# A change to a kernel

A Trainium2 kernel in Tile for eight cores. Each change is traced through the code before it is run; then its result is given, and at the end why.

## The inputs

From the reference program:

~~~python
kernel_name = 'mk_flamingo_gated_d1_seqx_r4_610644'
~~~

The reference program's inputs, by name, type and shape, before any split over the cores:

~~~text
x: bfloat16 [1, 2048, 256]
ctx_1024: bfloat16 [1, 1601, 256]
g_xattn: bfloat16 [1]
g_ffn: bfloat16 [1]
L0_xattn_Wq: bfloat16 [256, 32]
L0_xattn_bq: bfloat16 [32]
L0_xattn_Wk: bfloat16 [256, 32]
L0_xattn_bk: bfloat16 [32]
L0_xattn_Wv: bfloat16 [256, 32]
L0_xattn_bv: bfloat16 [32]
L0_xattn_Wo: bfloat16 [32, 256]
L0_xattn_bo: bfloat16 [256]
L0_ffn_router_w: bfloat16 [256, 8]
L0_ffn_router_b: bfloat16 [8]
L0_ffn_w1: bfloat16 [8, 256, 1024]
L0_ffn_b1: bfloat16 [8, 1024]
L0_ffn_w2: bfloat16 [8, 1024, 256]
L0_ffn_b2: bfloat16 [8, 256]
~~~

## The kernel

This version passes the check below.

~~~python
import concourse.bass as bass
import concourse.tile as tile
from concourse import mybir
from concourse.masks import make_identity
from concourse.kernels.custom_comms.mesh import tile_mesh_allgather_device, tile_mesh_alltoall_device
F32 = mybir.dt.float32
BF16 = mybir.dt.bfloat16
ACTF = mybir.ActivationFunctionType
ALU = mybir.AluOpType
AX = mybir.AxisListType
ENG = mybir.EngineType
S = 2048
SK = 1601
D = 256
NT = 13
E = 8
DFF = 1024
TOPK = 512
SCALE = 1.0 / (32.0 ** 0.5)
GROUPS = [list(range(8))]
NPASS = 6
LOCAL = 577
KW = [128, 128, 128, 128, 65, 128]
KWJ = [128, 128, 128, 128, 65] + [128] * 8
def input_shard_spec():
    return {"x": (None, ("core_a", "core_b", "hbm"), None)}
def kernel(tc, ins, outs):
    nc = tc.nc
    out = outs[0]
    ins = {k: v[:] for k, v in ins.items()}
    x = ins["x"][0]
    ctx = ins["ctx_1024"][0]
    with tc.sbuf_pool(name="const", bufs=1) as cp, \
            tc.sbuf_pool(name="work", bufs=2) as wp, \
            tc.manual_schedule(engines={ENG.PE, ENG.Activation, ENG.DVE, ENG.SP, ENG.Pool}):
        body(tc, nc, ins, out, x, ctx, cp, wp)
def body(tc, nc, ins, out, x, ctx, cp, wp):
    with tc.psum_pool(name="ps_h", bufs=2) as ps_h, \
            tc.psum_pool(name="ps_o", bufs=1) as ps_o, \
            tc.psum_pool(name="ps_m", bufs=1) as ps_m:
        x_sb = cp.tile([128, 2, D], BF16, name="x_sb")
        c_sb = cp.tile([128, 6, D], BF16, name="c_sb")
        wqkv = cp.tile([128, 3, 2, 32], BF16, name="wqkv")
        brow = cp.tile([1, 2, 32], BF16, name="brow")
        bvb = cp.tile([128, 32], BF16, name="bvb")
        wo = cp.tile([33, D], BF16, name="wo")
        gl = cp.tile([128, 2], BF16, name="gl")
        wr_b = cp.tile([128, 2, E], BF16, name="wr_b")
        rb_b = cp.tile([128, E], BF16, name="rb_b")
        b1n = cp.tile([64, 128], BF16, name="b1n")
        b2 = cp.tile([E, D], BF16, name="b2")
        warm = cp.tile([128, 1], F32, name="warm")
        dummy = cp.tile([128, 512], BF16, name="dummy")
        idb = cp.tile([128, 128], BF16, name="idb")
        make_identity(nc, idb[:])
        nc.gpsimd.dma_start(out=brow[:, 0], in_=ins["L0_xattn_bq"].unsqueeze(0))
        nc.gpsimd.dma_start(out=brow[:, 1], in_=ins["L0_xattn_bk"].unsqueeze(0))
        nc.vector.memset(warm[:], 0.0)
        nc.vector.memset(dummy[:], 0.0)
        wqa = cp.tile([128, 2, 2, 4, 32], BF16, name="wqa")
        nc.vector.memset(wqa[:], 0.0)
        rows = cp.tile([1, 6, 4, 32], BF16, name="rows")
        nc.vector.memset(rows[:], 0.0)
        for hh in range(4):
            nc.vector.memset(rows[:, hh, :, 1 + 4 * hh:5 + 4 * hh], 1.0)
        nc.vector.memset(rows[:, 5, :, 0:1], 1.0)
        ones = cp.tile([128, 128], BF16, name="ones")
        nc.vector.memset(ones[:], 1.0)
        va = cp.tile([128, 5, 8, 5], BF16, name="va")
        nc.vector.memset(va[:], 1.0)
        kvo = cp.tile([128, 168], BF16, name="kvo")
        nc.vector.memset(kvo[:, 128:168], 1.0)
        kvg = cp.tile([128, 8, 168], BF16, name="kvg")
        nc.scalar.dma_start(out=wqkv[:, 0], in_=ins["L0_xattn_Wq"].rearrange("(k p) c -> p k c", p=128))
        nc.scalar.dma_start(out=wqkv[:, 1], in_=ins["L0_xattn_Wk"].rearrange("(k p) c -> p k c", p=128))
        nc.scalar.activation(warm[:], warm[:], ACTF.Exp)
        nc.sync.dma_start(out=x_sb[:, 0], in_=x[0:128])
        nc.sync.dma_start(out=c_sb[:, 0:4], in_=ctx[0:512].rearrange("(t p) d -> p t d", p=128))
        nc.scalar.dma_start(out=wqkv[:, 2], in_=ins["L0_xattn_Wv"].rearrange("(k p) c -> p k c", p=128))
        nc.scalar.dma_start(out=bvb[:], in_=ins["L0_xattn_bv"].partition_broadcast(128))
        pid = nc.sync.partition_id()
        nc.sync.dma_start(out=c_sb[:, 5], in_=ctx[bass.ds(pid * 128 + LOCAL, 128)])
        nc.sync.dma_start(out=c_sb[0:65, 4], in_=ctx[512:LOCAL])
        nc.sync.dma_start(out=x_sb[:, 1], in_=x[128:256])
        w1 = [cp.tile([128, 2, DFF], BF16, name=f"w1_{e}") for e in range(E)]
        w2 = [cp.tile([128, 8, D], BF16, name=f"w2_{e}") for e in range(E)]
        def load_w1(e):
            nc.sync.dma_start(out=w1[e][:], in_=ins["L0_ffn_w1"][e].rearrange("(k p) f -> p k f", p=128))
        nc.sync.dma_start(out=b1n[:], in_=ins["L0_ffn_b1"].rearrange("e (f p) -> (e f) p", p=128))
        nc.sync.dma_start(out=wo[0:32], in_=ins["L0_xattn_Wo"])
        nc.sync.dma_start(out=wo[32:33], in_=ins["L0_xattn_bo"].unsqueeze(0))
        nc.sync.dma_start(out=gl[:, 0:1], in_=ins["g_xattn"].partition_broadcast(128))
        load_w1(0)
        nc.sync.dma_start(out=gl[:, 1:2], in_=ins["g_ffn"].partition_broadcast(128))
        nc.sync.dma_start(out=wr_b[:], in_=ins["L0_ffn_router_w"].rearrange("(k p) e -> p k e", p=128))
        nc.sync.dma_start(out=rb_b[:], in_=ins["L0_ffn_router_b"].partition_broadcast(128))
        nc.sync.dma_start(out=b2[:], in_=ins["L0_ffn_b2"])
        for e in range(1, E):
            load_w1(e)
        for e in range(E):
            nc.sync.dma_start(out=w2[e][:], in_=ins["L0_ffn_w2"][e].rearrange("(f p) d -> p f d", p=128))
        mhalf = cp.tile([128, 1], F32, name="mhalf")
        nc.gpsimd.memset(mhalf[:], -0.5)
        idf = cp.tile([128, 128], F32, name="idf")
        dsel = cp.tile([128, 16], BF16, name="dsel")
        dth = cp.tile([128, 16], F32, name="dth")
        thm = cp.tile([128, 1], F32, name="thm")
        dc = cp.tile([128, NPASS], F32, name="dc")
        thr = cp.tile([128, NPASS + 1], F32, name="thr")
        io16 = cp.tile([128, 16], F32, name="io16")
        mean_w = cp.tile([128, 128], F32, name="mean_w")
        ots = [cp.tile([33, 128], BF16, name=f"ot{t}") for t in range(2)]
        def late_constants():
            make_identity(nc, idf[:])
            nc.gpsimd.iota(io16[:], [[1, 16]], base=1, channel_multiplier=0, allow_small_or_imprecise_dtypes=True)
            nc.gpsimd.memset(mean_w[:], 1.0 / D)
            for t in range(2):
                nc.gpsimd.memset(ots[t][32:33], 1.0)
        def search_constants():
            with nc.allow_low_precision("0 and 1"):
                nc.vector.tensor_reduce(dsel[:], idb[:].rearrange("p (r n) -> p n r", n=16), AX.X, ALU.add)
            nc.vector.tensor_tensor(dth[:], dsel[:], io16[:], ALU.mult)
            nc.vector.tensor_reduce(thm[:], dth[:], AX.X, ALU.add)
            for i in range(NPASS):
                d = (17.0 ** -(i + 2) if i + 1 < NPASS else 0.0) - 17.0 ** -(i + 1)
                nc.vector.tensor_scalar(dc[:, i:i + 1], thm[:], d, None, ALU.mult)
            nc.vector.tensor_scalar(thr[:, 0:1], thm[:], 1.0 / 17.0, None, ALU.mult)
        def stats(src):
            st = wp.tile([128, 6], F32, name="st", tag="st")
            mv = wp.tile([128, 2], F32, name="mv", tag="mv")
            nc.vector.bn_stats(st[:], src)
            nc.vector.bn_aggr(mv[:], st[:])
            rs = wp.tile([128, 1], F32, name="rs", tag="rs")
            ve = wp.tile([128, 1], F32, name="ve", tag="ve")
            nc.vector.tensor_scalar(ve[:], mv[:, 1:2], 1e-5, None, ALU.add)
            nc.gpsimd.tensor_tensor(rs[:], ve[:], mhalf[:], ALU.pow)
            return mv, rs
        cols = cp.tile([128, 6], F32, name="cols")
        xnt = cp.tile([128, 2, 2, 128], BF16, name="xnt")
        qbd = [cp.tile([128, 4, 128], BF16, name=f"qbd{t}") for t in range(2)]
        def qnorm(t):
            mv, rs = stats(x_sb[:, t])
            xn = wp.tile([128, D], BF16, name="xn", tag="xn")
            nc.vector.tensor_scalar(xn[:], x_sb[:, t], mv[:, 0:1], rs[:, 0:1], ALU.subtract, ALU.mult)
            return xn
        def qtr(t, xn):
            pxt = ps_m.tile([128, 2, 128], BF16, name="pxt", tag="m")
            for k in range(2):
                nc.tensor.transpose(pxt[:, k], xn[:, k * 128:(k + 1) * 128], idb[:])
            nc.vector.tensor_copy(xnt[:, t], pxt[:])
        def qproj(t):
            pq = ps_m.tile([128, 128], F32, name="pq", tag="m")
            for k in range(2):
                nc.tensor.matmul(pq[:], lhsT=wqa[:, 0, k].rearrange("p g r -> p (g r)"), rhs=xnt[:, t, k], start=k == 0, stop=k == 1)
            nc.vector.scalar_tensor_tensor(
                qbd[t][:], pq[:].unsqueeze(1).to_broadcast([128, 4, 128]), cols[:, 4:5],
                cols[:, 0:4].unsqueeze(2).to_broadcast([128, 4, 128]), ALU.add, ALU.mult)
        ct = [cp.tile([128, 6, 128], BF16, name=f"ct{k}") for k in range(2)]
        kt = cp.tile([128, LOCAL], BF16, name="kt")
        ctf = [c[:].rearrange("p t q -> p (t q)") for c in ct]
        def kv_tr(pool, tag, js, act=False):
            n = len(js)
            w = sum(KW[j] for j in js)
            ptr = pool.tile([128, 2, n * 128], BF16, name="ptr", tag=tag)
            for i, j in enumerate(js):
                for k in range(2):
                    nc.tensor.transpose(ptr[:, k, i * 128:i * 128 + KW[j]], c_sb[0:KW[j], j, k * 128:(k + 1) * 128], idb[0:KW[j], 0:KW[j]])
            o = js[0] * 128
            if act:
                nc.vector.tensor_copy(ctf[0][:, o:o + w], ptr[:, 0, 0:w])
                nc.scalar.copy(ctf[1][:, o:o + w], ptr[:, 1, 0:w])
            else:
                for k in range(2):
                    nc.vector.tensor_copy(ctf[k][:, o:o + w], ptr[:, k, 0:w])
        def kv_k(pool, tag, js, dst, act=False):
            w = sum(KW[j] for j in js)
            o = js[0] * 128
            pk = pool.tile([128, w], F32, name="pk", tag=tag)
            for k in range(2):
                nc.tensor.matmul(pk[:], lhsT=wqa[:, 1, k].rearrange("p g r -> p (g r)"), rhs=ctf[k][:, o:o + w], start=k == 0, stop=k == 1)
            if act:
                nc.scalar.activation(dst, pk[:], ACTF.Identity, bias=cols[:, 5:6])
            else:
                nc.vector.tensor_scalar(dst, pk[:], cols[:, 5:6], None, ALU.add)
        def kv_v(pool, tag, js, dst):
            n = len(js)
            w = KW[js[0]]
            pv = pool.tile([128, n, 32], F32, name="pv", tag=tag)
            for i, j in enumerate(js):
                for k in range(2):
                    nc.tensor.matmul(pv[0:w, i], lhsT=ct[k][:, j, 0:w], rhs=wqkv[:, 2, k], start=k == 0, stop=k == 1)
            nc.vector.tensor_tensor(
                dst, pv[0:w, 0:n].rearrange("p t (h d) -> p t h d", h=8),
                bvb[0:w].rearrange("p (h d) -> p h d", h=8).unsqueeze(1).to_broadcast([w, n, 8, 4]), ALU.add)
        def ktile(j):
            return kt[:, j * 128:j * 128 + KWJ[j]] if j < 5 else kvg[:, j - 5, 0:128]
        def vtile(j, h):
            return va[0:KWJ[j], j, h] if j < 5 else kvg[:, j - 5, 128 + 5 * h:133 + 5 * h]
        x1 = cp.tile([128, 2, D], F32, name="x1")
        p_all = cp.tile([128, 2, E], F32, name="p_all")
        xtb = cp.tile([128, 2, 2, 128], BF16, name="xtb")
        tg = cp.tile([128, 2], F32, name="tg")
        wr = cp.tile([128, 2, E], F32, name="wr")
        rb = cp.tile([128, E], F32, name="rb")
        b1c = cp.tile([128, 64], F32, name="b1c")
        def scores(ps_s, t, j):
            w = KWJ[j]
            s = ps_s.tile([128, 2, 512], F32, name="s", tag="s")
            for half in range(2):
                g = 32 * (2 * (j % 2) + half)
                nc.tensor.matmul(s[0:w, half], lhsT=ktile(j)[g:g + 17],
                                 rhs=qbd[t][g:g + 17].rearrange("p h q -> p (h q)"), start=True, stop=True)
            ex = wp.tile([128, 8, 128], BF16, name="ex", tag="ex", bufs=3)
            nc.scalar.activation(ex[0:w].rearrange("p h q -> p (h q)"), s[0:w].rearrange("p a b -> p (a b)"), ACTF.Exp, scale=SCALE)
            return ex
        def av(o, ex, j):
            w = KWJ[j]
            for h in range(8):
                nc.tensor.matmul(o[:, h], lhsT=ex[0:w, h], rhs=vtile(j, h), start=(j == 0 and h == 0),
                                 stop=(j == NT - 1 and h == 7), skip_group_check=True)
        def post(t, o):
            r = wp.tile([128, 8], F32, name="r", tag="r")
            nc.vector.reciprocal(r[:], o[:, :, 4])
            on = wp.tile([128, 8, 4], BF16, name="on", tag="on")
            nc.vector.tensor_tensor(on[:], o[:, :, 0:4], r[:].unsqueeze(2).to_broadcast([128, 8, 4]), ALU.mult)
            yield
            pt = ps_m.tile([32, 128], BF16, name="pt", tag="m")
            nc.tensor.transpose(pt[:], on[:].rearrange("p h d -> p (h d)"), idb[:])
            nc.vector.tensor_copy(ots[t][0:32], pt[:])
            yield
            pp = ps_m.tile([128, D], F32, name="pp", tag="m")
            nc.tensor.matmul(pp[:], lhsT=ots[t][:], rhs=wo[:], start=True, stop=True)
            nc.vector.scalar_tensor_tensor(x1[:, t], pp[:], tg[:, 0:1], x_sb[:, t], ALU.mult, ALU.add)
            mv, rs = stats(x1[:, t])
            yield
            px = ps_m.tile([128, 2, 128], F32, name="px", tag="m")
            for k in range(2):
                nc.tensor.transpose(px[:, k], x1[:, t, k * 128:(k + 1) * 128], idf[:])
            xtf = wp.tile([128, 2, 128], F32, name="xtf", tag="xtf")
            nc.vector.tensor_copy(xtf[:], px[:])
            xb = wp.tile([128, D], BF16, name="xb", tag="xb")
            nc.vector.tensor_scalar(xb[:], x1[:, t], mv[:, 0:1], rs[:, 0:1], ALU.subtract, ALU.mult)
            yield
            pl = ps_m.tile([128, E], F32, name="pl", tag="m")
            for k in range(2):
                nc.tensor.matmul(pl[:], lhsT=xtf[:, k], rhs=wr[:, k], start=k == 0, stop=k == 1)
            pxb = ps_o.tile([128, 2, 128], BF16, name="pxb", tag="o") if t == 1 else ps_h.tile([128, 2, 128], BF16, name="pxb", tag="h")
            for k in range(2):
                nc.tensor.transpose(pxb[:, k], xb[:, k * 128:(k + 1) * 128], idb[:])
            lg = wp.tile([128, E], F32, name="lg", tag="lg")
            nc.vector.scalar_tensor_tensor(lg[:], pl[:], rs[:, 0:1], rb[:], ALU.mult, ALU.add)
            nm = wp.tile([128, 1], F32, name="nm", tag="nm")
            nc.vector.tensor_reduce(nm[:], lg[:], AX.X, ALU.max, negate=True)
            ss = wp.tile([128, 1], F32, name="ss", tag="ss")
            nc.scalar.activation(lg[:], lg[:], ACTF.Exp, bias=nm[:], accum_out=ss[:])
            nc.vector.tensor_copy(xtb[:, t], pxb[:])
            rr = wp.tile([128, 1], F32, name="rr", tag="rr")
            nc.vector.reciprocal(rr[:], ss[:])
            nc.vector.tensor_scalar(p_all[:, t], lg[:], rr[:], None, ALU.mult)
        h1 = {}
        todo1 = [(t, g) for t in range(2) for g in range(16)]
        cnt = [0]
        def bank(name):
            cnt[0] += 1
            if ps_y is None or cnt[0] % 2:
                return ps_h.tile([128, 512], F32, name=name, tag="h")
            return ps_y.tile([128, 512], F32, name=name, tag="y")
        ps_y = None
        def mm1(eng, hbank=False):
            if not todo1:
                return
            t, g = todo1.pop(0)
            e, fq = divmod(g, 2)
            if fq == 0:
                h1[t, e] = cp.tile([128, 8, 128], BF16, name=f"h1_{t}_{e}")
            ht = h1[t, e]
            ph = (ps_h.tile([128, 512], F32, name="ph", tag="h") if hbank else bank("ph"))[:].rearrange("p (a b) -> p a b", a=4)
            for i in range(4):
                f = fq * 4 + i
                for k in range(2):
                    nc.tensor.matmul(ph[:, i], lhsT=w1[e][:, k, f * 128:(f + 1) * 128], rhs=xtb[:, t, k], start=k == 0, stop=k == 1)
            b = b1c[:, g * 4:g * 4 + 4]
            if eng == "v":
                hu = wp.tile([128, 4, 128], BF16, name="hu", tag="hu", bufs=2)
                nc.vector.tensor_tensor(hu[:], ph, b[:].unsqueeze(2).to_broadcast([128, 4, 128]), ALU.add)
                nc.vector.tensor_scalar(ht[:, fq * 4:fq * 4 + 4], hu[:], 0.0, None, ALU.max)
            else:
                for i in range(4):
                    nc.scalar.activation(ht[:, fq * 4 + i], ph[:, i], ACTF.Relu, bias=b[:, i:i + 1])
        def wcopy(i):
            for par in range(2):
                nc.vector.tensor_copy(wqa[:, i, :, 2 * par:2 * par + 2, 1:17],
                                      wqkv[:, i].rearrange("p k (h c) -> p k h c", h=2))
        mv, rs = stats(x_sb[:, 0])
        wcopy(0)
        wcopy(1)
        xn0 = wp.tile([128, D], BF16, name="xn", tag="xn")
        nc.vector.tensor_scalar(xn0[:], x_sb[:, 0], mv[:, 0:1], rs[:, 0:1], ALU.subtract, ALU.mult)
        for i in range(2):
            for par in range(2):
                nc.vector.tensor_copy(rows[:, 4 + i, 2 * par:2 * par + 2, 1:17], brow[:, i].rearrange("o (h c) -> o h c", h=2))
        with tc.psum_pool(name="ps_s", bufs=2) as ps_s:
            pd = ps_s.tile([128, 512], F32, name="pd", tag="s")
            for i in range(7):
                nc.tensor.matmul(pd[:], lhsT=dummy[:, 0:128], rhs=dummy[:], start=True, stop=True)
            loc = list(range(4))
            kv_tr(ps_h, "h", loc, act=True)
            qtr(0, xn0)
            pcol = ps_o.tile([128, 6], F32, name="pcol", tag="o")
            for c in range(6):
                nc.tensor.matmul(pcol[:, c:c + 1], lhsT=rows[:, c].rearrange("o g r -> o (g r)"), rhs=ones[0:1, 0:1], start=True, stop=True)
            nc.vector.tensor_copy(cols[:], pcol[:])
            qproj(0)
            kv_tr(ps_h, "h", [5])
            kv_k(ps_s, "s", loc, kt[:, 0:512], act=True)
            kv_k(ps_h, "h", [5], kvo[:, 0:128])
            seq = [(t, j) for t in range(2) for j in range(NT)]
            exs = {0: scores(ps_s, 0, 0), 1: scores(ps_s, 0, 1)}
            kv_v(ps_o, "o", [5], kvo[:, 128:168].rearrange("p (t h d) -> p t h d", t=1, h=8)[:, :, :, 0:4])
            tile_mesh_allgather_device(tc, kvg[:], kvo[:], "R p f -> S p R f", replica_groups=GROUPS)
            late_constants()
            o = {}
            kv_v(ps_m, "m", loc, va[:, 0:4, :, 0:4])
            gen = None
            for n, (t, j) in enumerate(seq):
                if n + 2 < len(seq):
                    exs[n + 2] = scores(ps_s, *seq[n + 2])
                if j == 0:
                    o[t] = ps_o.tile([128, 8, 5], F32, name="o", tag="o")
                av(o[t], exs.pop(n), j)
                if n == 0:
                    kv_tr(ps_h, "h", [4])
                if n == 1:
                    kv_k(ps_h, "h", [4], kt[:, 512:LOCAL])
                    kv_v(ps_m, "m", [4], va[0:65, 4:5, :, 0:4])
                    xn1 = qnorm(1)
                if n == 5:
                    qtr(1, xn1)
                if n == 6:
                    qproj(1)
                if n == 8:
                    nc.vector.tensor_copy(wr[:], wr_b[:])
                    pcs = ps_m.tile([128, E], F32, name="pcs", tag="m")
                    for k in range(2):
                        nc.tensor.matmul(pcs[:], lhsT=mean_w[:], rhs=wr[:, k], start=k == 0, stop=k == 1)
                    nc.vector.tensor_tensor(wr[:], wr[:], pcs[:].unsqueeze(1).to_broadcast([128, 2, E]), ALU.subtract)
                    search_constants()
                    nc.vector.tensor_copy(rb[:], rb_b[:])
                    pb1 = ps_m.tile([128, 64], BF16, name="pb1", tag="m")
                    nc.tensor.transpose(pb1[:], b1n[:], idb[0:64, 0:64])
                    nc.vector.tensor_copy(b1c[:], pb1[:])
                if n == 9:
                    nc.scalar.activation(tg[:], gl[:], ACTF.Tanh)
                if n == 12:
                    gen = post(0, o[0])
                    next(gen)
                if n in (13, 14, 17, 18):
                    next(gen, None)
                if n == 18:
                    for eng in "vavav":
                        mm1(eng)
                if n > 18:
                    mm1("v")
                    if n % 2:
                        mm1("a")
        gt = cp.tile([128, 2, E], F32, name="gt")
        y = cp.tile([128, 2, D], BF16, name="y")
        with tc.psum_pool(name="ps_y", bufs=4, reuse_waits="tile") as ps_y:
            def mm2(t, e):
                py = (ps_y.tile([128, 512], F32, name="py", tag="y") if t == 0 or e >= 4 else ps_h.tile([128, 512], F32, name="py", tag="h"))[:].rearrange("p (a b) -> p a b", a=2)
                (pys if t == 0 else pyb).append(py)
                for i in range(2):
                    for f in range(8):
                        nc.tensor.matmul(py[:, i], lhsT=h1[t, e + i][:, f], rhs=w2[e + i][:, f], start=f == 0, stop=f == 7)
                        if f % 4 == 3:
                            yield
            def mm2h(c):
                for q in range(2):
                    py = (ps_h.tile([128, 512], F32, name="py", tag="h") if c == 0 else ps_y.tile([128, 512], F32, name="py", tag="y"))[:].rearrange("p (a b) -> p a b", a=4)
                    pyb.append(py)
                    for i in range(4):
                        e = 4 * q + i
                        for f in range(8):
                            nc.tensor.matmul(py[:, i], lhsT=h1[1, e][:, f], rhs=w2[e][:, f, c * 128:(c + 1) * 128], start=f == 0, stop=f == 7)
            def gateh(c):
                cs = slice(c * 128, (c + 1) * 128)
                for e in range(E):
                    py = pyb[2 * c + e // 4][:, e % 4]
                    nc.vector.scalar_tensor_tensor(x1[:, 1, cs] if e < 7 else yb[c][:], py, gt[:, 1, e:e + 1], x1[:, 1, cs], ALU.mult, ALU.add)
            yb = [cp.tile([128, 128], BF16, name=f"yb{c}") for c in range(2)]
            def quanta():
                for e in (0, 2):
                    yield from mm2(0, e)
            work2 = quanta()
            def fill(n):
                for _ in range(n):
                    if len(todo1) > 16:
                        mm1("a", hbank=True)
                    else:
                        next(work2, None)
            pyb = []
            def gate(t, e, py):
                for i in range(2):
                    nc.vector.scalar_tensor_tensor(x1[:, t] if e + i < 7 else y[:, t], py[:, i], gt[:, t, e + i:e + i + 1], x1[:, t], ALU.mult, ALU.add)
            pys = []
            for k, _ in enumerate(post(1, o[1])):
                fill((1, 1, 2, 2, 1)[k])
            ev = cp.tile([128, 8, 2], F32, name="ev")
            tile_mesh_alltoall_device(tc, ev[:], p_all[:], "R p t S -> S p R t", replica_groups=GROUPS)
            while len(pys) < 2 or len(todo1) > 16:
                fill(1)
            for _ in work2:
                pass
            evr = cp.tile([128, 2, 8, 16], F32, name="evr")
            nc.vector.tensor_copy(evr[:], ev[:].rearrange("p r t -> p t r").unsqueeze(3).to_broadcast([128, 2, 8, 16]))
            mm1("a")
            mm1("v")
            pvl = ps_m.tile([128, 2, 128], F32, name="pvl", tag="m")
            for t in range(2):
                nc.tensor.matmul(pvl[:, t], lhsT=evr[:, t].rearrange("p r n -> p (r n)"), rhs=idf[:], start=True, stop=True)
            for i in range(NPASS):
                cm = wp.tile([128, 256], BF16, name="cm", tag="cm")
                cn = wp.tile([128, 1], BF16, name="cn", tag="cn")
                with nc.allow_low_precision("counts up to 256 are exact in bf16"):
                    nc.vector.tensor_scalar(cm[:], pvl[:].rearrange("p a b -> p (a b)"), thr[:, i:i + 1], None, ALU.is_ge, ALU.add, accum_out=cn[:])
                u = wp.tile([128, 1], F32, name="u", tag="u")
                nc.vector.tensor_tensor(u[:], thr[:, i:i + 1], dc[:, i:i + 1], ALU.add)
                pc = ps_o.tile([128, 16], F32, name="pc", tag="o")
                if i in (1, 3, 5):
                    mm1("v")
                mm1("a")
                if i in (0, 2, 4):
                    mm1("a")
                nc.tensor.matmul(pc[:], lhsT=cn[:].to_broadcast([128, 128]), rhs=dsel[:], start=True, stop=True)
                ok = wp.tile([128, 16], F32, name="ok", tag="ok")
                nk = wp.tile([128, 1], F32, name="nk", tag="nk")
                nc.vector.tensor_scalar(ok[:], pc[:], float(TOPK) - 0.5, None, ALU.is_ge, ALU.add, accum_out=nk[:])
                nc.vector.scalar_tensor_tensor(thr[:, i + 1:i + 2], nk[:], 17.0 ** -(i + 1), u[:], ALU.mult, ALU.add)
            mine = thr[:, NPASS:NPASS + 1]
            tha = cp.tile([128, 8, 1], F32, name="tha")
            tile_mesh_allgather_device(tc, tha[:], mine, "R p f -> S p R f", replica_groups=GROUPS)
            while todo1:
                mm1("av"[len(todo1) % 2], hbank=True)
            for _ in mm2(0, 4):
                pass
            nc.vector.tensor_tensor(gt[:], p_all[:], tha[:].rearrange("p a b -> p (b a)").unsqueeze(1).to_broadcast([128, 2, E]), ALU.is_ge)
            nc.vector.scalar_tensor_tensor(gt[:], gt[:], tg[:, 1:2], p_all[:], ALU.mult, ALU.mult)
            def bias2a(t):
                pg = ps_m.tile([E, 128], F32, name="pg", tag="m")
                nc.tensor.transpose(pg[:], gt[:, t], idf[:])
                gtt = wp.tile([E, 128], BF16, name="gtt", tag="gtt")
                nc.vector.tensor_copy(gtt[:], pg[:])
                return gtt
            def bias2b(t, gtt):
                pb = ps_m.tile([128, D], F32, name="pb", tag="m")
                nc.tensor.matmul(pb[:], lhsT=gtt[:], rhs=b2[:], start=True, stop=True)
                nc.vector.tensor_tensor(x1[:, t], x1[:, t], pb[:], ALU.add)
            ya = cp.tile([128, 8, D], BF16, name="ya")
            yc = [cp.tile([128, 8, 128], BF16, name=f"yc{c}") for c in range(2)]
            ov = out[0].rearrange("(r t p) d -> t p r d", p=128, t=2)
            gtts = [bias2a(t) for t in range(2)]
            for t in range(2):
                bias2b(t, gtts[t])
            for _ in mm2(0, 6):
                pass
            for i, e in enumerate(range(0, E, 2)):
                gate(0, e, pys[i])
            tile_mesh_allgather_device(tc, ya[:], y[:, 0], "R p d -> S p R d", replica_groups=GROUPS)
            nc.sync.dma_start(out=ov[0], in_=ya[:])
            for c in range(2):
                mm2h(c)
                gateh(c)
                tile_mesh_allgather_device(tc, yc[c][:], yb[c][:], "R p d -> S p R d", replica_groups=GROUPS)
                nc.sync.dma_start(out=ov[1][:, :, c * 128:(c + 1) * 128], in_=yc[c][:])
~~~

## The check

Each version is built for the chip and then run in the instruction-level simulator with its race detector on. The run must end, and the outputs must be finite and agree with the reference within bounds. A version can fail by a data race, a semaphore race, a deadlock, NaN or inf, wrong values, a read of memory that it has not written, or a refusal by the build. The simulator fills memory that was never written with NaN and refuses most reads of bytes that still belong to an earlier tile. Tile gives a tile its slot at its first write; tiles of one tag take their slots in the order in which the code first writes them, while other ready work may be reordered; a deadlock over slots is found when the kernel is built. The race detector takes semaphore waits and drains, with what follows from them, as order. Queue order serves between TensorE's matmuls and transposes, except in the row-tile case below; on another engine it does not order a compute instruction's write after an earlier compute instruction's read, whatever the distance. It also counts as data races, when nothing orders them, two engines on one PSUM bank and 32-partition quadrant, reads included; two matmuls from different row tiles of one tiling mode into one bank and quadrant; and two Pool instructions in which different Q7 cores both read or both write the same 16 partitions, the cores being counted from each operand's start partition. A wait on an engine's compute instruction covers its earlier compute instructions. Most reads of SBUF or PSUM bytes last written under another tensor's name are refused, padding included.

## Change 1, to the kernel above

~~~diff
--- before.py
+++ after.py
@@ -90,11 +90,11 @@
         nc.sync.dma_start(out=wo[0:32], in_=ins["L0_xattn_Wo"])
         nc.sync.dma_start(out=wo[32:33], in_=ins["L0_xattn_bo"].unsqueeze(0))
         nc.sync.dma_start(out=gl[:, 0:1], in_=ins["g_xattn"].partition_broadcast(128))
-        load_w1(0)
         nc.sync.dma_start(out=gl[:, 1:2], in_=ins["g_ffn"].partition_broadcast(128))
         nc.sync.dma_start(out=wr_b[:], in_=ins["L0_ffn_router_w"].rearrange("(k p) e -> p k e", p=128))
         nc.sync.dma_start(out=rb_b[:], in_=ins["L0_ffn_router_b"].partition_broadcast(128))
         nc.sync.dma_start(out=b2[:], in_=ins["L0_ffn_b2"])
+        load_w1(0)
         for e in range(1, E):
             load_w1(e)
         for e in range(E):
@@ -262,7 +262,9 @@
         cnt = [0]
         def bank(name):
             cnt[0] += 1
-            if ps_y is None or cnt[0] % 2:
+            if ps_y is None:
+                return (ps_m if cnt[0] % 3 == 0 else ps_h).tile([128, 512], F32, name=name, tag="m" if cnt[0] % 3 == 0 else "h")
+            if cnt[0] % 2:
                 return ps_h.tile([128, 512], F32, name=name, tag="h")
             return ps_y.tile([128, 512], F32, name=name, tag="y")
         ps_y = None
@@ -338,54 +340,55 @@
                     qtr(1, xn1)
                 if n == 6:
                     qproj(1)
-                if n == 8:
+                if n == 7:
                     nc.vector.tensor_copy(wr[:], wr_b[:])
+                    nc.vector.tensor_copy(rb[:], rb_b[:])
+                    search_constants()
+                if n == 9:
                     pcs = ps_m.tile([128, E], F32, name="pcs", tag="m")
                     for k in range(2):
                         nc.tensor.matmul(pcs[:], lhsT=mean_w[:], rhs=wr[:, k], start=k == 0, stop=k == 1)
                     nc.vector.tensor_tensor(wr[:], wr[:], pcs[:].unsqueeze(1).to_broadcast([128, 2, E]), ALU.subtract)
-                    search_constants()
-                    nc.vector.tensor_copy(rb[:], rb_b[:])
                     pb1 = ps_m.tile([128, 64], BF16, name="pb1", tag="m")
                     nc.tensor.transpose(pb1[:], b1n[:], idb[0:64, 0:64])
                     nc.vector.tensor_copy(b1c[:], pb1[:])
-                if n == 9:
+                if n == 10:
                     nc.scalar.activation(tg[:], gl[:], ACTF.Tanh)
                 if n == 12:
                     gen = post(0, o[0])
                     next(gen)
-                if n in (13, 14, 17, 18):
+                if n in (13, 14, 15, 16):
                     next(gen, None)
-                if n == 18:
+                if n == 16:
                     for eng in "vavav":
                         mm1(eng)
-                if n > 18:
+                if n > 16:
                     mm1("v")
-                    if n % 2:
+                    if n % 3 == 1:
                         mm1("a")
         gt = cp.tile([128, 2, E], F32, name="gt")
         y = cp.tile([128, 2, D], BF16, name="y")
         with tc.psum_pool(name="ps_y", bufs=4, reuse_waits="tile") as ps_y:
             def mm2(t, e):
                 py = (ps_y.tile([128, 512], F32, name="py", tag="y") if t == 0 or e >= 4 else ps_h.tile([128, 512], F32, name="py", tag="h"))[:].rearrange("p (a b) -> p a b", a=2)
-                (pys if t == 0 else pyb).append(py)
+                pys.append(py)
                 for i in range(2):
                     for f in range(8):
                         nc.tensor.matmul(py[:, i], lhsT=h1[t, e + i][:, f], rhs=w2[e + i][:, f], start=f == 0, stop=f == 7)
                         if f % 4 == 3:
                             yield
             def mm2h(c):
-                for q in range(2):
+                for e0, ne in ((0, 4), (4, 4)) if c == 0 else ((0, 4), (4, 2), (6, 2)):
                     py = (ps_h.tile([128, 512], F32, name="py", tag="h") if c == 0 else ps_y.tile([128, 512], F32, name="py", tag="y"))[:].rearrange("p (a b) -> p a b", a=4)
-                    pyb.append(py)
-                    for i in range(4):
-                        e = 4 * q + i
+                    for i in range(ne):
+                        e = e0 + i
+                        pyb[c, e] = py[:, i]
                         for f in range(8):
                             nc.tensor.matmul(py[:, i], lhsT=h1[1, e][:, f], rhs=w2[e][:, f, c * 128:(c + 1) * 128], start=f == 0, stop=f == 7)
             def gateh(c):
                 cs = slice(c * 128, (c + 1) * 128)
                 for e in range(E):
-                    py = pyb[2 * c + e // 4][:, e % 4]
+                    py = pyb[c, e]
                     nc.vector.scalar_tensor_tensor(x1[:, 1, cs] if e < 7 else yb[c][:], py, gt[:, 1, e:e + 1], x1[:, 1, cs], ALU.mult, ALU.add)
             yb = [cp.tile([128, 128], BF16, name=f"yb{c}") for c in range(2)]
             def quanta():
@@ -398,7 +401,7 @@
                         mm1("a", hbank=True)
                     else:
                         next(work2, None)
-            pyb = []
+            pyb = {}
             def gate(t, e, py):
                 for i in range(2):
                     nc.vector.scalar_tensor_tensor(x1[:, t] if e + i < 7 else y[:, t], py[:, i], gt[:, t, e + i:e + i + 1], x1[:, t], ALU.mult, ALU.add)
~~~

### Trace

1. The diff, hunk by hunk.
   - `load_w1(0)` moves behind the `gl`, `wr_b`, `rb_b` and `b2` loads on the SP queue. It touches `w1[0]`.
   - `bank`: while `ps_y is None`, every third call takes a `ps_m` tile (tag "m", one bank) and the others take `ps_h` (tag "h", two banks).
   - The router constants move. `wr`, `rb` and `search_constants()` go to n == 7, `pcs` and `pb1`/`b1c` to n == 9, and `tg` to n == 10.
   - `post(0)` is now advanced at n = 12, 13, 14, 15, 16. The `mm1` calls start at n == 16, then run for n > 16, with an extra "a" at `n % 3 == 1`.
   - `mm2` appends to `pys` only. `mm2h(1)` uses three `ps_y` tiles. `pyb` becomes a dict keyed `(c, e)`.

2. The `load_w1(0)` move. Does anything read `w1[0]` before its load is issued? The only reader is `lhsT=w1[e][:, k, ...]` in `mm1`, first issued at n == 16. Tile derives the wait from the write to the read. The DMA is written earlier in the code, so only its time changes. Closed.

3. PSUM space for `bank`. The pools hold `ps_h` 2 banks, `ps_o` 1, `ps_m` 1, and `ps_s` two buffers of [128, 2, 512] F32, which is 4 banks. The total is 8. The new "m" tile of [128, 512] F32 is 2048 bytes per partition, exactly one bank, so the slot does not grow. Could the single "m" slot deadlock? Each "m" tile in `mm1` is filled by eight matmuls and drained by `tensor_tensor` or four activations inside the same call, before another "m" tile is first written. `post(0)` must also hold no "m" tile open. Its parts are pt, pp, px, pl, and pl is read by the `lg` instruction in the same part. The generator reaches its end at n = 16, before the five `mm1` calls. Closed.

4. The moved constants. `search_constants()` at n == 7 reads `idb`, `io16` and `dsel`. `io16` is written by `late_constants()` before the loop, and Tile orders Pool's write before the DVE read. `pcs` at n == 9 reads `wr` written at n == 7 and `mean_w` from `late_constants()`. Readers come later: `wr` and `rb` in pl and lg at n = 16, `b1c` in `mm1` at n = 16, `tg` in part three of `post` at n = 14 (set at n = 10). All writes precede. Closed.

5. `post(0)` trips. n = 12: `gen` is made and runs to the first yield (`r`, `on`). n = 13: pt. n = 14: pp, `x1[:, 0]`, stats. n = 15: px, `xtf`, `xb`. n = 16: pl, pxb, then `nc.vector.tensor_copy(xtb[:, t], pxb[:])` with t = 0, and the generator ends; `next(gen, None)` absorbs that. So `xtb[:, 0]` is written before the first `mm1`, in the same trip. `mm1` for t = 0 is supplied.

6. How many `mm1` calls does the loop make? `seq` has 2 × 13 = 26 entries, so n runs 0 to 25. `todo1` is `(t, g) for t in range(2) for g in range(16)`: the first 16 have t = 0, and index 16 is (1, 0).
   - n = 16: "vavav", 5 calls.
   - n = 17 to 25: `mm1("v")` nine times.
   - `n % 3 == 1` among 17 to 25 holds at 19, 22 and 25: three `mm1("a")`.
   
   The total is 5 + 9 + 3 = 17. The old code made 5, then 7 for n = 19 to 25, then 4 for odd n 19, 21, 23, 25, which is 16. That is exactly the t = 0 set. The new count is one more.

7. The last trip by hand. After n = 24: 5 + 8 + 2 = 15 calls. At n = 25 the "v" call is the 16th and pops (0, 15). Since 25 % 3 = 1, the "a" call is the 17th and pops (1, 0). Here e = 0 and fq = 0, so it creates `h1[1, 0]`. `cnt` is 17, 17 % 3 = 2, so the bank is from `ps_h`. It issues `nc.tensor.matmul(ph[:, i], lhsT=w1[e][:, k, ...], rhs=xtb[:, t, k], ...)` with t = 1.

8. Who has written `xtb[:, 1]` by then? The only writer of `xtb` is in `post`: `nc.vector.tensor_copy(xtb[:, t], pxb[:])`. For t = 1 it runs in `for k, _ in enumerate(post(1, o[1]))`, after the loop and after `ps_s` is closed. No memset of `xtb` exists. Could Tile move the later write ahead of this read? It tracks the read first and the write as WAR, so the write waits for the read. The matmul therefore reads `xtb[:, 1, 0]` and `xtb[:, 1, 1]` as they stand: never written, the simulator's NaN. `xtb` is in the bufs=1 "const" pool, with its own place that no earlier tile held.

9. Would a guard absorb the 17th call? `mm1` returns only on `if not todo1`; 16 entries remain at that point, so it proceeds. The NaN goes through `ph` and the Relu activations into `h1[1, 0][:, 0:4]`, which `mm2h` multiplies into the t = 1 rows. The popped entry is never recomputed, so even without a check the value would reach the output.

10. The remaining places. With 15 entries left, `len(todo1) > 16` is false, so `fill` advances `work2`; the `h1[0, *]` tiles it needs exist. `mm2h(1)` takes three `ps_y` tiles after the four `pys` tiles of bufs=4; `gate(0, ...)` is issued earlier and drains them. `pyb[c, e]` is set for e = 0 to 7 in both halves before `gateh(c)` reads it: (0,4),(4,4) and (0,4),(4,2),(6,2). Closed.

11. Weighing. Slots, constants and the dict are sound. One fault stands: the 17th `mm1` at n = 25 reads `xtb[:, 1]` before its only write, on every schedule. It should show first as a read of never-written memory, with NaN as the consequence if only values are watched.

Verdict before the run: it reads memory that it has not written, or goes out of bounds (chance of passing: 3 in 100).

### Result

The version read memory that it had not written, or went out of bounds.

~~~text
concourse.bass_interp.WorkerFailure: Worker process crashed during simulation: 1 (exit code 1), 2 (exit code 1), 3 (exit code 1), 4 (exit code 1), 5 (exit code 1), 6 (exit code 1), 7 (exit code 1), 8 (exit code 1)
Worker 1 raised RuntimeError: Attempt to read data for sbuf tensor xtb_222 (id: 62) accessed memory that's uninitialized
(The other workers' errors are in this exception's `raised`, and on stderr.)
~~~

## Trying a fix

Steps 7 and 8 found this fault: the message's `xtb_222` is `xtb`, read unwritten by the 17th `mm1`. The repair must keep the loop at 16 calls; dropping only the extra "a" at n = 25 leaves the other moves of the change in place.

~~~diff
--- before.py
+++ after.py
@@ -365,5 +365,5 @@
                 if n > 16:
                     mm1("v")
-                    if n % 3 == 1:
+                    if n in (19, 22):
                         mm1("a")
         gt = cp.tile([128, 2, E], F32, name="gt")
~~~

The loop now makes 5 + 9 + 2 = 16 calls, all with t = 0, so `xtb[:, 1]` is first read after `post(1, o[1])`. `cnt` also leaves the loop at 16, as in the passing kernel, so later banks alternate as before. The remaining risk is a second fault in the shared "m" bank or the third `ps_y` tile of `mm2h(1)`; both have their readers written before reuse, so a pass is likely. Chance of passing: 90 in 100.

The patched version passed the check.

The pass confirms that the 17th call was the fault, and the patch cures it, though it was not run on a chip. It gives up the extra "a" of n = 25. "The repair must keep the loop at 16 calls" is too strict: 16 is the most allowed, since after 15 `fill` would take (0, 15). Shortening "vavav" to "vava" also makes 16. No hunk was tested alone.

## Why change 1 failed

The deciding rule is the check's: a matmul's read of unwritten memory is refused. Tile's tracking cannot help, because it orders accesses as the code writes them and here the read is written first. Before the change the loop's 5 + 7 + 4 calls ended with the t = 0 entries.

On a chip (not run) the matmul would use whatever SBUF held, so the t = 1 outputs of tokens gated to expert 0 would in general be wrong.

The trace in hindsight. The forecast before the run was right, by the real cause. Steps 6 to 8 decided it, and a recount bears them out: 15 calls after n = 24, the 16th and 17th at n = 25, and 16 entries left when the 17th starts. The slot, constant and dict findings of steps 3, 4 and 10 agree with the pass of the patched version, which keeps those hunks.

To carry over. When a change moves, adds or re-times calls that pop a work list, count the pops over all trips and check that the code writes each popped entry's operand before the call that reads it.
